# A change to a kernel

A Trainium2 kernel in raw Bass for eight cores. Each change is traced through the code before it is run; then its result is given, and at the end why.

## The inputs

The reference program's inputs, by name, type and shape, before any split over the cores:

~~~text
L0_attn_x: float32 [8, 2048, 2048]
L0_attn_Wi: float32 [128, 2048]
L0_attn_Wo: float32 [2048, 128]
L0_attn_A_log: float32 [128, 16]
L0_attn_Wb: float32 [16, 128]
L0_attn_Wc: float32 [16, 128]
L0_attn_Wdt: float32 [128, 128]
L0_attn_b_dt: float32 [128]
L0_attn_Wg: float32 [128, 2048]
L0_ffn_w_norm: float32 [2048]
L0_ffn_w_gv: float32 [16384, 2048]
L0_ffn_w_out: float32 [2048, 8192]
~~~

## The kernel

This version passes the check below. Parts that the changes do not touch are left out, as marked.

~~~python
import contextlib
import numpy as np
import concourse.bass as bass
import concourse.mybir as mybir
from concourse.bass_utils import run_bass_kernel_spmd
F32 = mybir.dt.float32
BF16 = mybir.dt.bfloat16
FP8 = mybir.dt.float8e4
FP16 = mybir.dt.float16
ALU = mybir.AluOpType
AF = mybir.ActivationFunctionType
AX = mybir.AxisListType
S = 2048
D = 2048
NSC = 128
KST = 16
H = 8192
TS = 512
NTS = S // TS
DC = D // 128
HC = H // 128
NT = S // 128
EPS = 1e-5
QB = 127.0
MAGIC = 12582912.0
RING = 4
NX = 4
NSTEP = NTS * KST
NHALF = 5
NU = 3
NO = 4
NW = 3
NSET = 2 * HC
GATE, VAL = 1, 0
PB, PD, PC, PA = range(4)
CH = (("P1", PA, "A11", "B11", True), ("P7", PD, "S3", "T3", True),
# ... lines 37 to 39 left out
AOP = {"A11": 0, "A12": 1, "A22": 2, "S1": 3, "S2": 4, "S3": 5, "S4": 6}
SUM, SSQ, MU, MU2, VAR, SD, RS, V1, V2, SD2, RI, GM, HM, RH, SR, SUMB = range(16)
def n_sign(jp, h, i):
    p = (0, 2, 1, 3)[i] if jp == 0 else i
    return 4 * (2 * jp + (h == VAL)) + p + 1
def n_wsum(jp, h, name):
    return 4 * (2 * jp + (h == VAL)) + {"S3": 1, "S1": 2, "S2": 3, "S4": 4}[name]
def n_prod(n, name):
    order = ("P1", "P2", "P7", "P6", "P4", "P3", "P5") if n == 0 else tuple(c[0] for c in CH)
    return 7 * n + order.index(name) + 1
def n_snap(n, name):
    return 4 * n + ("p1", "p7", "u2", "u4").index(name) + 1
def n_gate(n, v):
    return 2 * (n // 2) + v + 1
def front_loads():
    seq = [("wi",), ("wg",)] + [("xq", 0, c) for c in range(4)] + [("wo",)]
    g = [0]
    def act(n=1):
        for _ in range(n):
            if g[0] < 2 * HC - 2:
                seq.append(("act", g[0]))
                g[0] += 1
    def dve(keep=False):
        if g[0] < 2 * HC - (0 if keep else 2):
            seq.append(("keep" if keep else "dve", g[0]))
            g[0] += 1
    act(2)
    for t in range(NSTEP + 22):
        q, k = divmod(t, KST)
        if t < NSTEP and q + 1 < NTS and k in (1, 3, 5, 7):
            seq.append(("xq", q + 1, (k - 1) // 2))
        act(2 if t < NSTEP and t % 4 == 3 else 1)
        if t >= NSTEP + 8:
            dve()
    for _ in range(NTS):
        dve()
        act()
    while g[0] < 2 * HC - 2:
        act()
        dve()
    dve(True)
    dve(True)
    return seq
def half_loads():
    seq, o = [], 0
    for n in range(NSET):
        jp, s = divmod(n, 4)
        if n == 0:
            seq += [("gv", 0, VAL, i) for i in (0, 2, 1, 3)]
        for i in range(4):
            if s in (0, 2) or jp == HC // 2 - 1:
                if o < 4 * HC:
                    seq.append(("out", o))
                    o += 1
            elif jp + 1 < HC // 2:
                seq.append(("gv", jp + 1, GATE if s == 1 else VAL, i))
    return seq
G_TILES = [(j, h) for j in range(2, HC) for h in (1, 0)] + [(0, 0), (1, 0), (0, 1), (1, 1)]
def build_program():
    nc = bass.Bass("TRN2", target_bir_lowering=False)
    st = contextlib.ExitStack()
    def din(name, shape):
        return nc.dram_tensor(name, shape, F32, kind="ExternalInput").ap()
    xq = din("xq", [NTS, 4, 128, 4 * TS])
    xn = din("xn", [NT, 128, D])
    wiT = din("wiT", [128, DC * NSC])
    wgT = din("wgT", [128, DC * NSC])
    wdtT = din("wdtT", [NSC, NSC])
    wbT = din("wbT", [NSC, KST])
    wcT = din("wcT", [NSC, KST])
    woT = din("woT", [NSC, D])
    alog = din("alog", [NSC, KST])
    bdt = din("bdt", [NSC, 1])
    wnrep = din("wnrep", [128, D])
    wgvt = din("wgvt", [HC, 2, 128, DC * 128])
    woutT = din("woutT", [HC, 128, D])
    out = nc.dram_tensor("out", [NT, 128, D], F32, kind="ExternalOutput").ap()
    u_sp = nc.dram_tensor("u_sp", [NT, HC // 2, 128, 256], F32, kind="Internal").ap()
    y_sp = nc.dram_tensor("y_sp", [NSC, S], F32, kind="Internal").ap()
    wo_sp = nc.dram_tensor("wo_sp", [NSC, D], BF16, kind="Internal").ap()
    qo_sp = nc.dram_tensor("qo_sp", [HC, 128, D // 2], BF16, kind="Internal").ap()
    def sb(stack, name, shape, dt, side="left"):
        return stack.enter_context(nc.sbuf_tensor(name, shape, dt, side=side))
    def ps(stack, name, shape, dt=F32):
        return stack.enter_context(nc.psum_tensor(name, shape, dt))
    onesf = sb(st, "onesf", [128, 128], F32)
    identf = sb(st, "identf", [128, 128], F32)
    identb = sb(st, "identb", [128, 128], BF16)
    magn = sb(st, "magn", [128, 1], F32)
    magp = sb(st, "magp", [128, 1], F32)
    epsc = sb(st, "epsc", [128, 1], F32)
# ... lines 131 to 198 left out
    py = ps(pA, "py", [NSC, TS])
# ... lines 200 to 205 left out
    def sem(name):
        return st.enter_context(nc.semaphore(name))
# ... lines 208 to 243 left out
    FL = front_loads()
    FM = {what[:2] if what[0] in ("act", "dve", "keep") else what: m
          for m, what in enumerate(FL)}
    R0 = -(len(FL) - 2) % RING
    def rslot(m):
        return (R0 + m) % RING
    def rturn(m):
        return (m - (rslot(m) - R0) % RING) // RING + 1
    HL = half_loads()
    HM_ = {what: m for m, what in enumerate(HL)}
    def hslot(m):
        return (4 + m) % NHALF
    def hturn(m):
        return (m - (hslot(m) - 4) % NHALF) // NHALF + 1
    def hap(m):
        return ring[:, hslot(m) * 1024:(hslot(m) + 1) * 1024]
    def col(kind, i, n=1):
        return st1[:, kind * NT + i:kind * NT + i + n]
    def half(buf, q):
        return buf[:, (q % 2) * TS:(q % 2 + 1) * TS]
    def akb(t):
        return ak[:, (t % 3) * TS:(t % 3 + 1) * TS]
    def rs(i):
        return res[:, (i % NX) * D:(i % NX + 1) * D]
    def qbi(i):
        return qb[:, (i % 2) * D:(i % 2 + 1) * D]
    xbf = q1[:].bitcast(BF16)
    def xb(q, c):
        return xbf[:, (q * DC + 4 * c) * TS:(q * DC + 4 * c + 4) * TS]
    T_OF = (Ta, Tb)
    def bop(p, name):
        B = lambda kh, q: q1[:, ((2 * p + q) * DC + 8 * kh) * TS:
                             ((2 * p + q) * DC + 8 * kh + 8) * TS]
        if name[0] == "T" and name != "T4":
            i = int(name[1]) - 1
            return T_OF[p][:, i * 8 * TS:(i + 1) * 8 * TS]
        return {"B11": B(0, 0), "B12": B(0, 1), "T4": B(0, 1), "B21": B(1, 0),
                "B22": B(1, 1)}[name]
    def n_T(p, name):
        return 4 * p + {"T3": 1, "T1": 2, "T2": 3, "T4": 4}[name]
    def aop(jp, h, name):
        c = ((2 * jp + (h == VAL)) % NW * 7 + AOP[name]) * 1024
        return wop[:, c:c + 1024]
    def wsrc(jp, h, i):
        return wgvt[2 * jp + i // 2, h][:, (i % 2) * 1024:(i % 2 + 1) * 1024]
    def osrc(i):
        return woutT[i // 2][:, (i % 2) * 1024:(i % 2 + 1) * 1024]
    def n_wfree(jp, h):
        if h == GATE:
            return n_prod(4 * (jp - 2) + 3, "P5") if jp >= 2 else 0
        return n_prod(4 * (jp - 1) + 2, "P5") if jp >= 1 else 0
    def bank(h, b):
        c = ((0 if h == GATE else 4) + b) * TS
        return pvg[:, c:c + TS]
    def bank2(h, b):
        c = ((0 if h == GATE else 4) + b) * TS
        return pvg[:, c:c + 2 * TS]
    def snap_of(i):
        return sn[:, i * TS:(i + 1) * TS]
    def two(buf, v):
        return buf[:, 2 * v * TS:(2 * v + 2) * TS]
    def ubm(m):
        return ub[:, (m % NU) * 2 * TS:(m % NU + 1) * 2 * TS]
    def four(ap):
        return ap.rearrange("p (j t w) -> p j t w", j=2, t=4)
    def quarter(n, v):
        return 2 * ((n // 2) % 2) + v
# ... lines 311 to 317 left out
    def wq(j):
        return (qoa if j < HC // 2 else qob)[:, j % (HC // 2) * D:(j % (HC // 2) + 1) * D]
    def stc(m):
        return ring[:, (m % 3) * 1024:(m % 3 + 1) * 1024]
    def acc(i):
        return pvg[:, (i % 2) * D:(i % 2 + 1) * D]
    def lt(i):
        return ta32[:, (i % 2) * D:(i % 2 + 1) * D]
    def bk(ap, b):
        return ap[:, b * TS:(b + 1) * TS]
    def tile_step(t):
        now = divmod(t - 16, 8) if 16 <= t < 16 + NT * 4 else (None, None)
        old = divmod(t - 24, 8) if t >= 24 and (t - 24) % 8 < 6 and (t - 24) // 8 < NT // 2 else (
            None, None)
        return now, old
    LASTS = NSTEP + 22
    def sp_program(e):
# ... lines 335 to 341 left out
        for m, what in enumerate(HL):
            if 1 <= m <= 4:
                e.wait_ge(s_sign, n_sign(0, GATE, hslot(m)))
            elif m > 4:
                half_free(e, HL[m - NHALF])
            half_load(e, m, what)
        for m in range(len(HL) - NHALF, len(HL)):
            half_free(e, HL[m])
        e.wait_ge(s_pr, n_prod(NSET - 3, "P5"))
        for i in range(NO):
            e.wait_ge(ofree[i], 16 * (2 * HC // NO))
        e.dma_start(out=ta32[:, 0:S], in_=y_sp).then_inc(s_y0, 16)
        e.dma_start(out=wo2, in_=wo_sp).then_inc(s_y0, 16)
        for i in range(NU):
            e.wait_ge(ufree[i], 16 * sum(m % NU == i for m in range(NSET - 2)))
        load_u(e, 0)
        load_qo(e, 0)
        load_u(e, 1)
        load_u(e, 2)
        for b in range(1, 4):
            load_qo(e, b)
        e.wait_ge(s_pr, n_prod(NSET - 1, "P5"))
        load_qo(e, 4)
        load_qo(e, 5)
# ... lines 366 to 368 left out
        e.wait_ge(s_tr2, 2)
        e.wait_ge(s_mx, NSET)
        for i in range(NU):
            e.wait_ge(ufree[i], 16 * sum(m % NU == i for m in range(NSET)))
        for c in range(4, 8):
            load_u(e, c)
# ... lines 375 to 388 left out
    def half_free(e, what):
        if what[0] == "gv":
            e.wait_ge(s_sign, n_sign(*what[1:]))
        elif what[1] < 2 * HC:
            e.wait_ge(s_oabs, what[1] + 1)
        else:
            e.wait_ge(s_qo, what[1] - 2 * HC + 1)
    def half_load(e, m, what):
        e.dma_start(out=hap(m), in_=wsrc(*what[1:]) if what[0] == "gv"
                    else osrc(what[1] % (2 * HC))).then_inc(hfull[hslot(m)], 16)
    def load_u(e, m):
        i, c = divmod(m, 8)
        if m >= 3:
            e.wait_ge(s_q2, m - 2)
        e.dma_start(out=stc(m).rearrange("p (j w) -> p j w", j=4),
                    in_=u_sp[i, 4 * c:4 * c + 4].rearrange("j p w -> p j w")).then_inc(
                        ust[m % 3], 16)
    def load_qo(e, b):
        o = (qoa if b < 8 else qob)[:, b % 8 * 4 * D:(b % 8 + 1) * 4 * D]
        e.dma_start(out=o.bitcast(BF16).rearrange("p (j w) -> p j w", j=4),
                    in_=qo_sp[4 * b:4 * b + 4].rearrange("j p w -> p j w")).then_inc(qoin[b], 16)
    def load_ln(e, i):
        if i < 2:
            e.wait_ge(s_yr, 2)
        else:
            e.wait_ge(outd[i % 2], 16 * (i // 2))
        e.dma_start(out=lt(i), in_=xn[i]).then_inc(ltin[i % 2], 16)
    def pe_program(e):
# ... lines 417 to 431 left out
        def dt_mm(q):
            e.wait_ge(s_zb, q + 1)
            e.wait_ge(s_gs, q + 1)
            if q == 0:
                e.wait_ge(s_wdt, 2)
            e.matmul(pg[:], wdt_s[:], half(zbf, q), start=True, stop=True).then_inc(s_dtm, 1)
        def bcast(t, dst, c, done):
            q, k = divmod(t, KST)
            e.matmul(dst[:], wbc_b[:, c + k:c + k + 1].broadcast_to((NSC, 128)), half(zbf, q),
                     start=True, stop=True).then_inc(done, 1)
        def wo_mm(i, h):
            q = i // 4
            if i % 4 == 0 and h == 0:
                e.wait_ge(s_ybf, q + 1)
            if i == 0 and h == 0:
                m = FM[("wo",)]
                e.wait_ge(rfree[rslot(m)], rturn(m))
            if i or h:
                e.wait_ge(s_add, 2 * i + h)
            for c in range(2):
# ... lines 452 to 455 left out
        def trans(i, h):
            if h == 0:
                e.wait_ge(s_qb, i + 1)
            if i or h:
                e.wait_ge(s_q1, 2 * i + h)
            for k in range(8):
                r = e.transpose(ptr[:, k * 128:(k + 1) * 128],
                                qbi(i)[:, (8 * h + k) * 128:(8 * h + k + 1) * 128], identb[:])
            r.then_inc(s_ptr, 1)
# ... lines 465 to 472 left out
        for t in range(LASTS):
            q, k = divmod(t, KST)
            if t < NSTEP:
# ... lines 476 to 479 left out
                if t + 1 < NSTEP:
                    bcast(t + 1, pc, KST, s_pc)
                if k == 0 and q:
                    e.wait_ge(s_yf, q)
                e.matmul(py[:], identf[:], half(pk, t), start=(k == 0),
                         stop=(k == KST - 1)).then_inc(s_yacc, 1)
                if q + 1 < NTS:
                    if k in (2, 4, 6, 8):
                        zg_mm(q + 1, (k - 2) // 2)
                    elif k == 10:
                        dt_mm(q + 1)
            (g, s), (go, so) = tile_step(t)
            if g is not None:
                a, b = 2 * g, 2 * g + 1
                if s == 0:
                    wo_mm(a, 1)
                elif s == 1:
                    wo_mm(b, 0)
                elif s == 2:
                    wo_mm(b, 1)
                elif s == 7 and b + 1 < NT and (b + 1) % 4:
                    wo_mm(b + 1, 0)
            if go is not None:
                a, b = 2 * go, 2 * go + 1
                if 1 <= so < 5:
                    trans(*((a, 0), (a, 1), (b, 0), (b, 1))[so - 1])
            if t < NSTEP and k == KST - 1:
                wo_mm(4 * q, 0)
        for b in range(NTS):
            e.wait_ge(s_dg, b + 1)
            if b >= 2:
                e.wait_ge(s_c1, b - 1)
            e.matmul((pb, pc)[b % 2][:], onesf[:], dg[:, (b % 2) * TS:(b % 2 + 1) * TS],
                     start=True, stop=True).then_inc(s_cm, 1)
        e.wait_ge(s_red, 1)
        e.matmul(pwo[:, 0:1], onesf[:], red2[:, 0:1], start=True, stop=True).then_inc(s_tot, 1)
        e.wait_ge(s_c1, NTS)
        e.wait_ge(s_mean, 1)
        def product(n, x):
            jp, tp, h = n // 4, (n // 2) % 2, 1 - n % 2
            name, b, a, t2, first = CH[x]
            if name == "P1":
                if n >= 2:
                    e.wait_ge(s_yc, n - 1)
                    e.wait_ge(s_sn, n_snap(n - 2, "u4"))
                if n == 2 * HC // 2:
                    e.wait_ge(s_ord, 1)
            elif name == "P6":
                e.wait_ge(s_sn, n_snap(n, "p1"))
            elif name == "P5":
                e.wait_ge(s_sn, n_snap(n, "u2"))
            elif name == "P4":
                e.wait_ge(s_sn, n_snap(n, "p7"))
            elif n >= 2 and name == "P7":
                e.wait_ge(s_x, n - 1)
            if name == "P7" and n == NSET - 1:
                e.wait_ge(s_red2, 1)
            if tp == 0:
                if a[0] == "A":
                    e.wait_ge(s_sign, n_sign(jp, h, {"A11": 0, "A12": 1, "A22": 3}[a]))
                else:
                    e.wait_ge(s_wsum, n_wsum(jp, h, a))
            if t2[0] == "T" and jp == 0:
                e.wait_ge(s_T, n_T(tp, t2))
            w, m, o = aop(jp, h, a), bop(tp, t2), bank(h, b)
            for k in range(8):
                r = e.matmul(o, w[:, k * 128:(k + 1) * 128], m[:, k * TS:(k + 1) * TS],
                             start=(first and k == 0), stop=(k == 7), skip_group_check=not first)
            r.then_inc(s_pr, 1)
        def max_rows(g, h):
            n = NSET - 3 + 2 * g
            e.wait_ge(s_mx, 2 * (n // 2) + 2)
            for i in range(8):
                r = e.transpose(bank2(h, 0)[:, i * 128:(i + 1) * 128],
                                Mx[:, (8 * g + i) * 128:(8 * g + i + 1) * 128], identf[:])
            r.then_inc(s_tr2, 1)
        def rows(g, h):
            for k in (0, 1):
                e.wait_ge(s_dgs, 2 * g + k + 1)
                if k == 0:
                    e.wait_ge(s_x, NSET - 1 + g)
                    e.wait_ge(s_yc, NSET - 1 + g)
                o = bank2(h, 2 - 2 * k)
                for b in range(2):
                    r = e.matmul(o[:, b * TS:(b + 1) * TS], onesf[:],
                                 dg2[:, (2 * k + b) * TS:(2 * k + b + 1) * TS], start=True,
                                 stop=True)
                r.then_inc(s_rows, 1)
        for n in range(NSET):
            for x in ((0, 2, 1, 3, 4) if n == 0 else (0, 1, 2, 3, 4)):
                product(n, x)
            if n == NSET - 2:
                max_rows(0, VAL)
            if n == NSET - 1:
                product(n, 5)
                rows(0, GATE)
            else:
                product(n, 5)
                if n == HC - 1:
                    e.wait_ge(s_ored, 1)
                    e.matmul(bank(GATE, PC)[:, 0:1], onesf[:], red2[:, 1:2], start=True,
                             stop=True).then_inc(s_otot, 1)
            product(n, 6)
        def mm2_begin(i):
            if i < 8:
                if i == 0:
                    e.wait_ge(s_yr, 1)
                    e.wait_ge(s_s2b, 1)
                    e.wait_ge(s_y0, 32)
            if i == 1:
                e.wait_ge(s_yr, 2)
                e.wait_ge(s_s2b, 2)
            if i >= 2:
                e.wait_ge(s_rd, i - 1)
            for b in range(4):
                e.matmul(acc(i)[:, b * TS:(b + 1) * TS], yr[:, i * 128:(i + 1) * 128],
                         wo2[:, b * TS:(b + 1) * TS], start=True, stop=False)
        def mm2(i, c):
            e.wait_ge(s_q2, 8 * i + c + 1)
            for j in range(8 * c, 8 * c + 8):
                if i == 0 and j % 4 == 0:
                    e.wait_ge(qoin[j // 4], 16)
                w = wq(j)
                for b in range(4):
                    r = e.matmul(acc(i)[:, b * TS:(b + 1) * TS],
                                 q2c[(i % 2) * 8 + c][:, j % 8 * 128:(j % 8 + 1) * 128],
                                 w[:, b * TS:(b + 1) * TS], start=False, stop=(j == HC - 1))
            if c == 7:
                r.then_inc(s_mm2, 1)
        mm2_begin(0)
        mm2(0, 0)
        mm2(0, 1)
        max_rows(1, VAL)
        for c in range(4, 8):
            mm2(0, c - 2)
            if c == 5:
                rows(1, VAL)
        mm2(0, 6)
        mm2(0, 7)
# ... lines 619 to 624 left out
        for b in range(4):
            e.matmul(bk(acc(i), b), yr[:, i * 128:(i + 1) * 128], wo2[:, b * TS:(b + 1) * TS],
                     start=True, stop=False)
            for j in range(HC):
                if b == 0 and j % 8 == 0:
                    e.wait_ge(s_q2, 8 * i + j // 8 + 1)
                r = e.matmul(bk(acc(i), b), q2c[(i % 2) * 8 + j // 8][:, j % 8 * 128:(j % 8 + 1) * 128],
                             bk(wq(j), b), start=False, stop=(j == HC - 1))
            r.then_inc(s_lmm, 1)
    def dve_program(e):
        n_chain = [0]
        def done(r):
            n_chain[0] += 1
            r.then_inc(s_dve, 1)
            e.wait_ge(s_dve, n_chain[0])
        def mark(r):
            n_chain[0] += 1
            r.then_inc(s_dve, 1)
            return n_chain[0]
        def cast(what, o):
            m = FM[what]
            e.wait_ge(rfull[rslot(m)], 16 * rturn(m))
            e.tensor_copy(out=o, in_=rap[rslot(m)]).then_inc(rfree[rslot(m)], 1)
        def abs_tile(kind):
# ... lines 649 to 658 left out
            else:
                keep_n.append(mark(r))
        g_order = [(m, w[1]) for m, w in enumerate(FL) if w[0] in ("dve", "keep")]
        g_next, keep_n = [0], []
# ... lines 663 to 676 left out
        def dt_w(q):
            d = half(dt_s, q)
            e.wait_ge(s_ln, q + 1)
            e.tensor_add(out=d, in0=d, in1=sp2[:]).then_inc(s_dt, 1)
            e.wait_ge(s_dt, q + 1)
            e.tensor_mul(out=half(w_s, q), in0=d, in1=pz[:]).then_inc(s_w, 1)
        def mul_u(t):
            q = t // KST
            e.wait_ge(s_pb, t + 1)
            if t % KST == 0:
                e.wait_ge(s_w, q + 1)
            e.tensor_mul(out=half(uk, t), in0=half(w_s, q), in1=pb[:]).then_inc(s_uk, 1)
# ... lines 689 to 708 left out
        def y_out(q):
            e.wait_ge(s_yacc, 16 * q + 16)
            e.wait_ge(s_gs, q + 1)
            if q >= 1:
                e.wait_ge(s_ysp, 16 * (q + 1))
            e.tensor_mul(out=yf[:], in0=py[:], in1=half(gsil, q)).then_inc(s_yf, 1)
            e.wait_ge(s_yf, q + 1)
            if q >= 2:
                e.wait_ge(s_pwo, 2 * (4 * (q - 2) + 3) + 2)
            e.tensor_copy(out=half(ybf, q), in_=yf[:]).then_inc(s_ybf, 1)
        def add_res(i, h):
            r = rs(i)[:, h * 1024:(h + 1) * 1024]
            e.wait_ge(s_pwo, 2 * i + h + 1)
            if h == 0:
                e.wait_ge(xfull[i % NX], 16 * (i // NX + 1))
            e.scalar_tensor_tensor(out=r, in0=pwo[:], scalar=1.0, in1=r, op0=ALU.mult, op1=ALU.add,
                                   accum_out=col(SUMB if h else SUM, i)).then_inc(s_add, 1)
        def mean(i0):
            c = lambda k: col(k, i0, 2)
            e.wait_ge(s_add, 2 * i0 + 4)
            done(e.tensor_add(out=c(SUM), in0=c(SUM), in1=c(SUMB)))
            done(e.tensor_scalar_mul(out=c(MU), in0=c(SUM), scalar1=1.0 / D))
            done(e.tensor_mul(out=c(MU2), in0=c(MU), in1=c(MU)))
        def stats(i0):
            c = lambda k: col(k, i0, 2)
            e.wait_ge(s_sq, i0 + 2)
            e.scalar_tensor_tensor(out=c(VAR), in0=c(SSQ), scalar=1.0 / D, in1=c(MU2),
                                   op0=ALU.mult, op1=ALU.subtract).then_inc(s_var, 1)
        def stats2(i0):
            c = lambda k: col(k, i0, 2)
            e.wait_ge(s_rt, i0 + 1)
            done(e.reciprocal(out=c(RS), in_=c(SD)))
            done(e.tensor_mul(out=c(V1), in0=c(VAR), in1=c(RS)))
            e.tensor_mul(out=c(V2), in0=c(V1), in1=c(RS)).then_inc(s_v2, 1)
        g_marks = {}
        def g_of(i):
            if i == 0:
                e.wait_ge(s_wn, 16)
            e.wait_ge(s_sq, i + 1)
            done(e.scalar_tensor_tensor(out=rs(i), in0=rs(i), scalar=col(MU, i), in1=wnb[:],
                                        op0=ALU.subtract, op1=ALU.mult))
            g_marks[i] = mark(e.tensor_reduce(out=col(GM, i), in_=rs(i), axis=AX.X, op=ALU.max,
                                              apply_absolute_value=True))
        def scales(i0):
            c = lambda k: col(k, i0, 2)
            e.wait_ge(s_dve, g_marks[i0 + 1])
            e.wait_ge(s_rt, i0 + 2)
            done(e.reciprocal(out=c(RI), in_=c(SD2)))
            done(e.tensor_mul(out=c(RI), in0=c(RI), in1=c(RS)))
            done(e.tensor_mul(out=c(HM), in0=c(GM), in1=c(RI)))
            done(e.tensor_scalar_max(out=hcl[:, i0:i0 + 2], in0=c(HM), scalar1=EPS))
            done(e.reciprocal(out=c(RH), in_=hcl[:, i0:i0 + 2]))
            done(e.scalar_tensor_tensor(out=c(SR), in0=c(RH), scalar=QB, in1=c(RI), op0=ALU.mult,
                                        op1=ALU.mult))
        def round_up(i):
            e.tensor_scalar(out=rs(i), in0=rs(i), scalar1=col(SR, i), scalar2=MAGIC, op0=ALU.mult,
                            op1=ALU.add).then_inc(s_rnd, 1)
        def tsum(p, x):
            def sub(name, a, b):
                e.tensor_tensor(out=bop(p, name), in0=bop(p, a), in1=bop(p, b),
                                op=ALU.subtract).then_inc(s_T, 1)
            if x == 0:
                e.wait_ge(s_q1, 2 * (8 * p + 7) + 2)
                sub("T3", "B22", "B12")
            elif x == 1:
                sub("T1", "B12", "B11")
            elif x == 2:
                e.wait_ge(s_T, n_T(p, "T1"))
                sub("T2", "B22", "T1")
                e.wait_ge(s_T, n_T(p, "T2"))
            elif x == 3:
                sub("T4", "B21", "T2")
        dt_w(0)
        mul_u(0)
        for t in range(LASTS):
            q, k = divmod(t, KST)
            if t < NSTEP:
                scan(t)
                if q + 1 < NTS and k == 13:
                    dt_w(q + 1)
            (g, s), (go, so) = tile_step(t)
            if g is not None:
                a, b = 2 * g, 2 * g + 1
                if s == 0:
                    add_res(a, 0)
                elif s == 1:
                    add_res(a, 1)
                elif s == 2:
                    add_res(b, 0)
                elif s == 3:
                    add_res(b, 1)
                    mean(a)
                elif s == 4:
                    g_of(a)
                elif s == 5:
                    stats(a)
                    g_of(b)
                elif s == 6:
                    stats2(a)
                elif s == 7:
                    scales(a)
                    round_up(a)
            if go is not None and so == 0:
                round_up(2 * go + 1)
            if t < NSTEP:
                if k == KST - 1:
                    y_out(q)
            elif t >= NSTEP + 8:
                abs_tile("dve")
            if t == NSTEP + 3:
# ... lines 819 to 821 left out
                e.wait_ge(s_ybf, NTS)
            if t > NSTEP + 3 and t % 2 == 0 and t < NSTEP + 12:
                tsum(0, (t - NSTEP - 4) // 2)
        e.wait_ge(s_qb, NT)
# ... lines 826 to 854 left out
        def wsums(jp, h):
            A = lambda name: aop(jp, h, name)
            def tt(o, a, b, op):
                e.tensor_tensor(out=A(o), in0=a, in1=b, op=op, saturate=False).then_inc(s_wsum, 1)
# ... lines 859 to 867 left out
        def combine(n, v):
            h, m, q = 1 - n % 2, 2 * (n // 2) + v, quarter(n, v)
            p, snv, sgv = bank2(h, 2 * v), two(sn, v), two(sg, v)
            s_done = s_x if v == 0 else s_yc
            e.wait_ge(s_pr, n_prod(n, "P4" if v == 0 else "P5"))
            e.wait_ge(s_sn, n_snap(n, "u2" if v == 0 else "u4"))
            if h == GATE:
                if n >= 1:
                    e.wait_ge(s_mx, n_gate(n - 1, v))
                e.tensor_add(out=sgv, in0=p, in1=snv).then_inc(s_done, 1)
                e.wait_ge(s_done, n + 1)
                cc = c1b[:, q * TS:(q + 1) * TS].rearrange("p (b w) -> p b w", b=1).broadcast_to(
                    (128, 2, TS))
                o3 = sgv.rearrange("p (b w) -> p b w", b=2)
                e.scalar_tensor_tensor(out=o3, in0=o3, scalar=wsc[:, 2:3], in1=cc, op0=ALU.mult,
                                       op1=ALU.mult).then_inc(s_g, 1)
            else:
                o = ubm(m).rearrange("p (t j w) -> p j t w", j=2, t=4)
                if m >= NU:
                    e.wait_ge(ufree[m % NU], 16 * (m // NU))
                e.tensor_add(out=o, in0=four(p), in1=four(snv)).then_inc(s_done, 1)
                e.wait_ge(s_done, n + 1)
                e.wait_ge(s_silu, n_gate(n - 1, v))
                e.tensor_mul(out=o, in0=o, in1=four(sgv)).then_inc(s_u, 1)
        def largest(n, v):
            m, q = 2 * (n // 2) + v, quarter(n, v)
            o = Mx[:, q * TS:(q + 1) * TS].rearrange("p (t w) -> p t w", t=4)
            a = two(sg, v).rearrange("p (t j w) -> p j t w", j=2, t=4)
            e.wait_ge(s_ua, m + 1)
            if m < 2:
                e.wait_ge(s_mx0, 1)
            if n >= 4:
                e.wait_ge(s_mx, m - 3)
            done(e.tensor_max(out=o, in0=a[:, 0], in1=o))
            e.tensor_max(out=o, in0=a[:, 1], in1=o).then_inc(s_mx, 1)
        def mean_out():
            e.wait_ge(s_oabs, 2 * HC)
            e.tensor_reduce(out=red2[:, 1:2], in_=acco[:], axis=AX.X, op=ALU.add).then_inc(
                s_ored, 1)
            e.wait_ge(s_otot, 1)
            e.tensor_scalar(out=wsc[:, 3:4], in0=bank(GATE, PC)[:, 0:1], scalar1=1.0 / (H * D),
                            scalar2=EPS, op0=ALU.mult, op1=ALU.max).then_inc(s_ord, 1)
            e.wait_ge(s_ord, 1)
            done(e.reciprocal(out=wsc[:, 4:5], in_=wsc[:, 3:4]))
            e.tensor_scalar_mul(out=wsc[:, 5:6], in0=wsc[:, 3:4], scalar1=1.0 / QB).then_inc(
                s_so, 1)
        def max_cols(g, h):
            e.wait_ge(s_tr2, g + 1)
            e.tensor_reduce(out=hcl[:, 8 * g:8 * g + 8].rearrange("p (t w) -> p t w", w=1),
                            in_=bank2(h, 0).rearrange("p (t w) -> p t w", t=8), axis=AX.X,
                            op=ALU.max).then_inc(s_red2, 1)
        def out_scales(g):
            s = slice(8 * g, 8 * g + 8)
            c = lambda kind: col(kind, 8 * g, 8)
            e.wait_ge(s_red2, g + 1)
            done(e.tensor_mul(out=c2c[:, s], in0=hcl[:, s], in1=c1c[:, s]))
            done(e.tensor_scalar_max(out=c2c[:, s], in0=c2c[:, s], scalar1=EPS))
            done(e.reciprocal(out=hcl[:, s], in_=c2c[:, s]))
            done(e.scalar_tensor_tensor(out=hcl[:, s], in0=hcl[:, s], scalar=QB, in1=c1c[:, s],
                                        op0=ALU.mult, op1=ALU.mult))
            done(e.tensor_scalar(out=c2c[:, s], in0=c2c[:, s], scalar1=wsc[:, 5:6], scalar2=None,
                                 op0=ALU.mult))
            done(e.tensor_scalar_mul(out=c(V1), in0=c(RS), scalar1=2.0))
            done(e.scalar_tensor_tensor(out=c(V2), in0=c(MU), scalar=-1.0, in1=c(V1),
                                        op0=ALU.mult, op1=ALU.mult))
            done(e.reciprocal(out=c(HM), in_=c2c[:, s]))
            done(e.tensor_mul(out=c(HM), in0=c(HM), in1=c(V1)))
        def diags(g):
            if g:
                e.wait_ge(s_rows, 2)
            else:
                e.wait_ge(s_pr, n_prod(NSET - 3, "P5"))
            for k, ap in enumerate((hcl, col(HM, 0, NT))):
                for i in range(8):
                    r = e.tensor_scalar(out=dg2[:, (8 * k + i) * 128:(8 * k + i + 1) * 128],
                                        in0=identf[:], scalar1=ap[:, 8 * g + i:8 * g + i + 1],
                                        scalar2=None, op0=ALU.mult)
                r.then_inc(s_dgs, 1)
        def y_rows(g, h):
            e.wait_ge(s_rows, 2 * g + 2)
            e.wait_ge(s_y0, 32)
            e.tensor_mul(out=yr[:, 2 * g * TS:2 * (g + 1) * TS],
                         in0=ta32[:, 2 * g * TS:2 * (g + 1) * TS],
                         in1=bank2(h, 0)).then_inc(s_yr, 1)
        def quant(m):
# ... lines 953 to 960 left out
            done(e.tensor_tensor(out=u3, in0=u3, in1=sc, op=ALU.mult))
            if i >= 2 and c == 0:
                e.wait_ge(s_mm2, i - 1)
            if m in (0, 4):
                e.wait_ge(s_pr, n_prod(NSET - (3 if m < 4 else 1), "P5"))
            e.tensor_scalar(out=q2c[(i % 2) * 8 + c], in0=uc, scalar1=MAGIC, scalar2=-MAGIC,
                            op0=ALU.add, op1=ALU.add).then_inc(s_q2, 1)
        for i in (0, 2):
            a = ring[:, i * 1024:(i + 1) * 1024]
            e.tensor_scalar(out=a, in0=a, scalar1=wsc[:, 1:2], scalar2=MAGIC, op0=ALU.mult,
                            op1=ALU.add).then_inc(s_tsd, 1)
        wsums(0, GATE)
        for n in range(NSET):
            jp, s = divmod(n, 4)
            if n >= 1:
                combine(n - 1, 1)
            if s == 0 and n:
                wsums(jp, VAL)
            elif s == 3 and jp + 1 < HC // 2:
                wsums(jp + 1, GATE)
            if n == NSET - 1:
                diags(0)
            if n == 0:
                wsums(0, VAL)
            if n >= 1 and n % 2 == 0:
                largest(n - 1, 0)
            if n == NSET - 2:
                largest(n - 1, 1)
                max_cols(0, VAL)
            if n == NSET - 1:
                y_rows(0, GATE)
                quant(0)
                quant(1)
            combine(n, 0)
            if n == NSET - 2:
                out_scales(0)
            elif n >= 1 and n % 2 == 0:
                largest(n - 1, 1)
            if n == HC - 1:
                mean_out()
        combine(NSET - 1, 1)
        largest(NSET - 1, 0)
        largest(NSET - 1, 1)
        quant(2)
        quant(3)
        max_cols(1, VAL)
        out_scales(1)
        diags(1)
        for c in range(4, 8):
            quant(c)
            if c == 5:
                y_rows(1, VAL)
        def finish(i):
            c = lambda k: col(k, i)
            e.wait_ge(s_mm2, i + 1)
            e.wait_ge(s_lnt, i + 1)
            e.scalar_tensor_tensor(out=lt(i), in0=acc(i), scalar=c2c[:, i:i + 1], in1=lt(i),
                                   op0=ALU.mult, op1=ALU.add,
                                   accum_out=col(SUM, i)).then_inc(s_r2, 1)
            e.wait_ge(s_r2, i + 1)
            done(e.tensor_scalar_mul(out=c(MU), in0=c(SUM), scalar1=1.0 / D))
            done(e.tensor_mul(out=c(MU2), in0=c(MU), in1=c(MU)))
            e.wait_ge(s_rd, i + 1)
            e.scalar_tensor_tensor(out=c(VAR), in0=c(SSQ), scalar=1.0 / D, in1=c(MU2),
                                   op0=ALU.mult, op1=ALU.subtract).then_inc(s_var2, 1)
            e.wait_ge(s_sd2, i + 1)
            done(e.reciprocal(out=c(RS), in_=c(SD)))
            e.tensor_scalar(out=lt(i), in0=lt(i), scalar1=c(MU), scalar2=c(RS), op0=ALU.subtract,
                            op1=ALU.mult).then_inc(s_fin, 1)
        for i in range(NT - 1):
            for c in range(8):
                quant(8 * (i + 1) + c)
            if i < NT - 2:
                finish(i)
# ... lines 1035 to 1065 left out
    def act_program(e):
        n_chain = [0]
        def done(r):
            n_chain[0] += 1
            r.then_inc(s_act, 1)
            e.wait_ge(s_act, n_chain[0])
        g_order = [(m, w[1]) for m, w in enumerate(FL) if w[0] == "act"]
        g_next = [0]
        def abs_tile(n=1):
            for _ in range(n):
                if g_next[0] >= len(g_order):
                    return
                m, i = g_order[g_next[0]]
                g_next[0] += 1
                e.wait_ge(rfull[rslot(m)], 16 * rturn(m))
                e.activation(out=rap[rslot(m)], in_=rap[rslot(m)], func=AF.Abs,
                             accum_out=accg[:, i:i + 1]).then_inc(rfree[rslot(m)], 1)
        def xload(i):
            if i < NT:
                e.dma_start(out=rs(i), in_=xn[i]).then_inc(xfull[i % NX], 16)
        def zg_out(q):
            e.wait_ge(s_zg, q + 1)
            if q >= 2:
                e.wait_ge(s_pc, 16 * (q - 1))
            e.copy(out=half(zbf, q), in_=pz[:]).then_inc(s_zb, 1)
            if q >= 2:
                e.wait_ge(s_yf, q - 1)
            e.activation(out=half(gsil, q), in_=pg[:], func=AF.Silu).then_inc(s_gs, 1)
# ... lines 1094 to 1113 left out
        def square(i):
            e.wait_ge(s_add, 2 * i + 2)
            if i >= 1:
                e.wait_ge(s_sq, i)
            e.activation(out=sqj[:], in_=rs(i), func=AF.Square,
                         accum_out=col(SSQ, i)).then_inc(s_sq, 1)
        def root(i0, k):
            c = lambda kind: col(kind, i0, 2)
            e.wait_ge(s_v2 if k else s_var, i0 // 2 + 1)
            if i0 == 0 and k == 0:
                e.wait_ge(s_vconst, 4)
            e.activation(out=c(SD2 if k else SD), in_=c(V2 if k else VAR), func=AF.Sqrt,
                         bias=epsc[:]).then_inc(s_rt, 1)
        def round_down(i):
            e.wait_ge(s_rnd, i + 1)
            if i >= 2:
                e.wait_ge(s_ptr, 2 * (i - 2) + 2)
            e.activation(out=qbi(i), in_=rs(i), func=AF.Identity, bias=magn[:]).then_inc(s_qb, 1)
        def trans_out(i, h):
            ts, c0 = i // 4, (i % 4) * 128
            o = q1[:, (ts * DC + 8 * h) * TS:(ts * DC + 8 * h + 8) * TS].rearrange(
                "p (k w) -> p k w", k=8)[:, :, c0:c0 + 128]
            e.wait_ge(s_ptr, 2 * i + h + 1)
            e.copy(out=o, in_=ptr.ap().rearrange("p (k w) -> p k w", k=8)).then_inc(s_q1, 1)
# ... lines 1138 to 1142 left out
        for t in range(LASTS):
            q, k = divmod(t, KST)
            if t < NSTEP and q + 1 < NTS:
                if k == 10:
                    zg_out(q + 1)
                elif k == 11:
                    softplus(q + 1)
            abs_tile(2 if t < NSTEP and t % 4 == 3 else 1)
            (g, s), (go, so) = tile_step(t)
            if g is not None:
                if s == 6:
                    root(2 * g, 0)
                elif s == 7:
                    root(2 * g, 1)
                elif s == 2:
                    square(2 * g)
                elif s == 4:
                    square(2 * g + 1)
            if go is not None:
# ... lines 1162 to 1178 left out
        def sign(jp, h, i, a):
            o = aop(jp, h, ("A11", "A12", None, "A22")[i]) if i != 2 else wa21[:]
            if i == 2 and (jp, h) != (0, GATE):
                e.wait_ge(s_wsum, n_wsum(jp, h, "S1") - 4)
            if i == 0 and n_wfree(jp, h):
                e.wait_ge(s_pr, n_wfree(jp, h))
            e.activation(out=o, in_=a, func=AF.Sign, bias=magn[:], saturate=False).then_inc(
                s_sign, 1)
        n_scaled = [2]
        def tern(jp, h, i):
            n_scaled[0] += 1
            e.wait_ge(s_ts, n_scaled[0])
            sign(jp, h, i, hap(HM_[("gv", jp, h, i)]))
        def abs_out(i):
            m = HM_[("out", i)]
            e.wait_ge(hfull[hslot(m)], 16 * hturn(m))
            e.activation(out=hap(m), in_=hap(m), func=AF.Abs,
                         accum_out=acco[:, i:i + 1]).then_inc(s_oabs, 1)
        def store_out(i):
            e.wait_ge(s_qo, i + 1)
            e.dma_start(out=qo_sp[i // 2][:, (i % 2) * 512:(i % 2 + 1) * 512],
                        in_=qo_t[:, (i % NO) * 1024:(i % NO + 1) * 1024].bitcast(
                            BF16)).then_inc(ofree[i % NO], 16)
        def tern_out(i):
            m = HM_[("out", 2 * HC + i)]
            e.wait_ge(hfull[hslot(m)], 16 * hturn(m))
            if i == 0:
                e.wait_ge(s_so, 1)
            r = e.activation(out=hap(m), in_=hap(m), func=AF.Identity, scale=wsc[:, 4:5],
                             bias=magp[:])
            n_chain[0] += 1
            r.then_inc(s_act, 1)
            if i >= 1:
                store_out(i - 1)
            e.wait_ge(s_act, n_chain[0])
            if i >= NO:
                e.wait_ge(ofree[i % NO], 16 * (i // NO))
            e.activation(out=qo_t[:, (i % NO) * 1024:(i % NO + 1) * 1024], in_=hap(m),
                         func=AF.Sign, bias=magn[:], saturate=False).then_inc(s_qo, 1)
        SN = {"p1": (0, "P1", PA), "u2": (1, "P6", PA), "u4": (2, "P5", PA), "p7": (3, "P7", PD)}
        def snap(n, name):
            i, prod, b = SN[name]
            e.wait_ge(s_pr, n_prod(n, prod))
            if n >= 1:
                e.wait_ge(s_x if i < 2 else s_yc, n)
            e.copy(out=snap_of(i), in_=bank(1 - n % 2, b)).then_inc(s_sn, 1)
        def through(n, v):
            h, m, q = 1 - n % 2, 2 * (n // 2) + v, quarter(n, v)
            if h == GATE:
                e.wait_ge(s_g, n_gate(n, v))
                e.activation(out=two(sg, v), in_=two(sg, v), func=AF.Silu).then_inc(s_silu, 1)
            else:
                e.wait_ge(s_u, m + 1)
                e.dma_start(out=u_sp[4 * q:4 * q + 4, n // 4].rearrange("t p w -> p t w"),
                            in_=ubm(m).rearrange("p (t w) -> p t w", t=4)).then_inc(
                                ufree[m % NU], 16)
                e.activation(out=two(sg, v), in_=ubm(m), func=AF.Abs).then_inc(s_ua, 1)
        n_o = [0]
        def job(n, i):
            jp, s = divmod(n, 4)
            if s in (0, 2) or jp == HC // 2 - 1:
                o = n_o[0]
                if o < 2 * HC:
                    abs_out(o)
                elif o < 4 * HC:
                    tern_out(o - 2 * HC)
                else:
                    return
                n_o[0] += 1
            elif jp + 1 < HC // 2:
                tern(jp + 1, GATE if s == 1 else VAL, i)
        for x, i in enumerate((0, 2, 1, 3)):
            if i % 2 == 0:
                e.wait_ge(s_tsd, i // 2 + 1)
            else:
                e.wait_ge(s_ts, i // 2 + 1)
            sign(0, GATE, i, ring[:, i * 1024:(i + 1) * 1024])
        for n in range(NSET):
            snap(n, "p1")
            if n >= 1:
                through(n - 1, 0)
            if n == 0:
                tern(0, VAL, 0)
                tern(0, VAL, 2)
            else:
                snap(n, "p7")
                job(n, 0)
                through(n - 1, 1)
            if n == 0:
                snap(n, "p7")
                tern(0, VAL, 1)
            snap(n, "u2")
            if n == 0:
                tern(0, VAL, 3)
                job(n, 0)
            job(n, 1)
            job(n, 2)
            job(n, 3)
            if n == NSET - 2:
                store_out(2 * HC - 1)
            if n == NSET - 1:
                rows_out(e, 0, GATE)
            snap(n, "u4")
        through(NSET - 1, 0)
        through(NSET - 1, 1)
        def scale_ln(i):
            e.wait_ge(ltin[i % 2], 16 * (i // 2 + 1))
            e.activation(out=lt(i), in_=lt(i), func=AF.Identity, scale=col(V1, i),
                         bias=col(V2, i)).then_inc(s_lnt, 1)
        rows_out(e, 1, VAL)
        def finish(i):
            e.wait_ge(s_r2, i + 1)
            e.activation(out=acc(i), in_=lt(i), func=AF.Square,
                         accum_out=col(SSQ, i)).then_inc(s_rd, 1)
            e.wait_ge(s_var2, i + 1)
            e.activation(out=col(SD, i), in_=col(VAR, i), func=AF.Sqrt,
                         bias=epsc[:]).then_inc(s_sd2, 1)
        for i in range(NT - 1):
            scale_ln(i)
            if i < NT - 2:
                finish(i)
        i, c = NT - 1, lambda k: accg[:, k:k + 1]
        scale_ln(i)
        for b in range(4):
            if b == 0:
                finish(i - 1)
            e.wait_ge(s_lr2, b + 1)
            e.activation(out=bk(acc(i), b), in_=bk(lt(i), b), func=AF.Square,
                         accum_out=c(4 + b)).then_inc(s_lsq, 1)
        e.wait_ge(s_lvar, 1)
        e.wait_ge(s_lsq, 4)
        e.activation(out=c(12), in_=c(7), func=AF.Sqrt, scale=1.0 / D, bias=c(11)).then_inc(
            s_lsd, 1)
# ... lines 1312 to 1317 left out
    def rows_out(e, g, h):
        e.wait_ge(s_rows, 2 * g + 1)
        if g == 0:
            e.wait_ge(s_silu, NSET)
        e.copy(out=s2b[:, 2 * g * TS:2 * (g + 1) * TS], in_=bank2(h, 2)).then_inc(s_s2b, 1)
    def pool_program(e):
# ... lines 1324 to 1336 left out
        def decay(t):
            q, k = divmod(t, KST)
            if t == 0:
                e.wait_ge(s_nega, 1)
            if k == 0:
                e.wait_ge(s_dt, q + 1)
            if t >= 3:
                e.wait_ge(s_st, t - 2)
            e.tensor_scalar(out=akb(t), in0=half(dt_s, q), scalar1=nega[:, k:k + 1], scalar2=1.0,
                            op0=ALU.mult, op1=ALU.add).then_inc(s_ak, 1)
        decay(0)
        decay(1)
        for t in range(LASTS):
            q, k = divmod(t, KST)
            if t < NSTEP and q + 1 < NTS and k in (1, 3, 5, 7):
                c = (k - 1) // 2
                m = FM[("xq", q + 1, c)]
                e.wait_ge(rfull[rslot(m)], 16 * rturn(m))
                e.tensor_copy(out=xb(q + 1, c), in_=rap[rslot(m)]).then_inc(rfree[rslot(m)], 1)
            if t + 2 < NSTEP:
                decay(t + 2)
            if k == 1 and 0 < q <= NTS:
                e.wait_ge(s_yf, q)
                e.dma_start(out=y_sp[:, (q - 1) * TS:q * TS], in_=yf[:]).then_inc(s_ysp, 16)
        e.wait_ge(s_mean, 1)
        def scale(a):
            e.tensor_scalar(out=a, in0=a, scalar1=wsc[:, 1:2], scalar2=MAGIC, op0=ALU.mult,
                            op1=ALU.add).then_inc(s_ts, 1)
        def scale_half(jp, h, i):
            m = HM_[("gv", jp, h, i)]
            e.wait_ge(hfull[hslot(m)], 16 * hturn(m))
            scale(hap(m))
        for i in (1, 3):
            scale(ring[:, i * 1024:(i + 1) * 1024])
        for i in (0, 2, 1, 3):
            scale_half(0, VAL, i)
        e.memset(Mx[:], 0.0).then_inc(s_mx0, 1)
        for jp in range(1, HC // 2):
            for h in (GATE, VAL):
                for i in range(4):
                    scale_half(jp, h, i)
# ... lines 1378 to 1388 left out
def kernel(L0_attn_x, L0_attn_Wi, L0_attn_Wo, L0_attn_A_log, L0_attn_Wb,
# ... lines 1390 to 1394 left out
    B = x.shape[0]
# ... lines 1396 to 1407 left out
    for b in range(B):
# ... lines 1409 to 1411 left out
        m["xn"] = f(x[b]).reshape(NT, 128, D)
        in_maps.append(m)
    res = run_bass_kernel_spmd(nc, in_maps, core_ids=list(range(B)))
    out = np.empty((B, S, D), np.float32)
# ... lines 1416 to 1419 left out
~~~

## The check

Each version is built for the chip and then run in the instruction-level simulator with its race detector on. The run must end, and the outputs must be finite and agree with the reference within bounds. A version can fail by a data race, a semaphore race, a deadlock, NaN or inf, wrong values, a read of memory that it has not written, or a refusal by the build. The simulator fills memory that was never written with NaN and refuses most reads of bytes that still belong to an earlier tile.

## Change 1, to the kernel above

~~~diff
--- before.py
+++ after.py
@@ -80,19 +80,26 @@
     dve(True)
     dve(True)
     return seq
+ABS_SETS = 44
+def out_jobs(n):
+    if n >= NSET - 4:
+        return 2
+    if n % 2:
+        return 0
+    if n == ABS_SETS - 2:
+        return 2 * HC - 6 * (ABS_SETS // 2 - 1)
+    return 6 if n < ABS_SETS else 3
 def half_loads():
     seq, o = [], 0
     for n in range(NSET):
         jp, s = divmod(n, 4)
         if n == 0:
             seq += [("gv", 0, VAL, i) for i in (0, 2, 1, 3)]
-        for i in range(4):
-            if s in (0, 2) or jp == HC // 2 - 1:
-                if o < 4 * HC:
-                    seq.append(("out", o))
-                    o += 1
-            elif jp + 1 < HC // 2:
-                seq.append(("gv", jp + 1, GATE if s == 1 else VAL, i))
+        for i in range(out_jobs(n)):
+            seq.append(("out", o))
+            o += 1
+        if s in (1, 3) and jp + 1 < HC // 2:
+            seq += [("gv", jp + 1, GATE if s == 1 else VAL, i) for i in range(4)]
     return seq
 G_TILES = [(j, h) for j in range(2, HC) for h in (1, 0)] + [(0, 0), (1, 0), (0, 1), (1, 1)]
 def build_program():
@@ -522,7 +529,7 @@
                 if n >= 2:
                     e.wait_ge(s_yc, n - 1)
                     e.wait_ge(s_sn, n_snap(n - 2, "u4"))
-                if n == 2 * HC // 2:
+                if n == ABS_SETS:
                     e.wait_ge(s_ord, 1)
             elif name == "P6":
                 e.wait_ge(s_sn, n_snap(n, "p1"))
@@ -575,7 +582,7 @@
                 rows(0, GATE)
             else:
                 product(n, 5)
-                if n == HC - 1:
+                if n == ABS_SETS - 1:
                     e.wait_ge(s_ored, 1)
                     e.matmul(bank(GATE, PC)[:, 0:1], onesf[:], red2[:, 1:2], start=True,
                              stop=True).then_inc(s_otot, 1)
@@ -996,7 +1003,7 @@
                 out_scales(0)
             elif n >= 1 and n % 2 == 0:
                 largest(n - 1, 1)
-            if n == HC - 1:
+            if n == ABS_SETS - 1:
                 mean_out()
         combine(NSET - 1, 1)
         largest(NSET - 1, 0)
@@ -1234,19 +1241,20 @@
                                 ufree[m % NU], 16)
                 e.activation(out=two(sg, v), in_=ubm(m), func=AF.Abs).then_inc(s_ua, 1)
         n_o = [0]
-        def job(n, i):
+        def jobs(n, part):
             jp, s = divmod(n, 4)
-            if s in (0, 2) or jp == HC // 2 - 1:
+            k = out_jobs(n)
+            first = (k + 2) // 3
+            for i in range(first) if part == 0 else range(first, k):
                 o = n_o[0]
                 if o < 2 * HC:
                     abs_out(o)
-                elif o < 4 * HC:
+                else:
                     tern_out(o - 2 * HC)
-                else:
-                    return
                 n_o[0] += 1
-            elif jp + 1 < HC // 2:
-                tern(jp + 1, GATE if s == 1 else VAL, i)
+            if s in (1, 3) and jp + 1 < HC // 2:
+                for i in (0,) if part == 0 else (1, 2, 3):
+                    tern(jp + 1, GATE if s == 1 else VAL, i)
         for x, i in enumerate((0, 2, 1, 3)):
             if i % 2 == 0:
                 e.wait_ge(s_tsd, i // 2 + 1)
@@ -1262,7 +1270,7 @@
                 tern(0, VAL, 2)
             else:
                 snap(n, "p7")
-                job(n, 0)
+                jobs(n, 0)
                 through(n - 1, 1)
             if n == 0:
                 snap(n, "p7")
@@ -1270,10 +1278,8 @@
             snap(n, "u2")
             if n == 0:
                 tern(0, VAL, 3)
-                job(n, 0)
-            job(n, 1)
-            job(n, 2)
-            job(n, 3)
+                jobs(n, 0)
+            jobs(n, 1)
             if n == NSET - 2:
                 store_out(2 * HC - 1)
             if n == NSET - 1:
~~~

### Trace

**Step 1, the diff by hunk.**
- `out_jobs(n)` and `ABS_SETS = 44`: new schedule of the woutT half-tiles per set.
- `half_loads()`: a set's "out" entries come from `out_jobs(n)`, then its four "gv" entries. This alters HL, HM_, `hslot`, `hturn` and the `hfull` counts.
- PE `product`: the wait on `s_ord` moves from n = 64 to n = 44.
- PE main loop: the `s_ored` wait and the one-column matmul into `bank(GATE, PC)` move from n = 63 to n = 43.
- DVE: `mean_out()` moves from n = 63 to n = 43 (`red2`, `wsc` columns 3 to 5, `s_ored`, `s_ord`, `s_so`).
- ACT: `job(n, i)` becomes `jobs(n, part)` and its calls are replaced. `store_out(2 * HC - 1)` stays at n = 126.

**Step 2, totals.** HC = 64, NSET = 128. Even n from 0 to 40 give 21 × 6 = 126. n = 42 gives 128 - 6 × 21 = 2, so the abs pass ends there with 128. Even n from 44 to 122 give 40 × 3 = 120. n = 124, 125, 126 and 127 give 2 each, 8 in all. The total is 256 = 4 * HC, so every half-tile is loaded twice as before. `tern_out` indices reach 127, and the dropped `return` is not needed.

**Step 3, does ACT consume HL in HL's order?** For n = 0, HL is gv VAL 0, 2, 1, 3, then outs 0 to 5. ACT runs `tern` 0, 2, 1, 3, then `jobs(0, 0)` with first = 8 // 3 = 2, then the other four. At n = 1 there are no outs, and gv GATE 0 in part 0 is followed by 1, 2, 3 in part 1. At n = 44, k = 3 and first = 5 // 3 = 1: one out, then two. Odd sets with outs are only 125 and 127, where jp = 31 and there is no gv. Each set's order matches HL, and Pool's `scale_half` order over gv is unchanged, so `n_scaled` still agrees.

**Step 4, ring slots.** m = 0 to 4 map to slots 4, 0, 1, 2, 3. HL[0..3] are gv and HL[4] is out 0, as before. For m = 5 (out 1, slot 4) SP runs `half_free(e, HL[0])`, which waits for `n_sign(0, VAL, 0)`, the read of that slot by Sign. For an abs tile it waits `s_oabs >= o + 1`, and for a second-pass tile `s_qo >= i + 1`, each posted by the last reader. Reuse of a slot and the next increment of its `hfull` thus follow the previous consumer. This closes for overwrites and for the semaphore counts.

**Step 5, the mean at n = 43.** Question: is `bank(GATE, PC)` free when the one-column matmul writes it? Set 43 is VAL (1 - 43 % 2 = 0); the GATE banks hold set 42. DVE runs `combine(42, 1)`, the reader of banks 2 and 3, at n = 43, and waits on its `s_done` before going on. It then runs `combine(43, 0)` and `mean_out()`, whose reduce posts `s_ored`. PE waits for `s_ored` before that matmul. The next GATE set is 44, and its P1 waits for `s_ord`, posted by the `tensor_scalar` that reads the column. The bank is safe on both sides.

Question: can these waits form a cycle? `mean_out` waits `s_oabs >= 128`. ACT issues the last abs at n = 42 (k = 2, first = 1, one in each part), before any set-43 snap. PE stands before product(43, 6), so P4 of set 43 is already issued and `combine(43, 0)` can finish. `tern_out(0)` comes at n = 44 and waits for `s_so`. Before that, ACT needs snap p1 and p7 of set 44, which need `s_ord`; DVE posts `s_ord` without set 44. No cycle is found here.

**Step 6, the second pass through a middle set.** At n = 44 ACT runs `tern_out(0)`, then 1 and 2. Each `tern_out(i)` issues `store_out(i - 1)`, which waits `s_qo >= i`, already produced by an earlier instruction on ACT. `qo_t` slot i % 4 is guarded by `ofree[i % NO] >= 16 * (i // NO)`; for i = 4 that is 16, from store 0, issued within `tern_out(1)`. This holds.

**Step 7, the last sets.** After n = 122, 120 second-pass tiles are done, so `s_qo` reaches 120 (i = 0 to 119).
- n = 124: i = 120, 121; `s_qo` reaches 122.
- n = 125: i = 122, 123; `s_qo` reaches 124.
- n = 126: i = 124, 125; `s_qo` reaches 126.
- n = 127: i = 126, 127 are due.

The untouched lines after `jobs(n, 1)` read `if n == NSET - 2: store_out(2 * HC - 1)`, so ACT calls `store_out(127)` at n = 126. Its first line is `e.wait_ge(s_qo, i + 1)`, a wait for 128.

Question: can anything else raise `s_qo` to 128? The only printed increment is `.then_inc(s_qo, 1)` on the Sign activation in `tern_out`, an ACT instruction. The two missing ones, for i = 126 and 127, stand later in ACT's own program, in `jobs(127, 0)` and `jobs(127, 1)`. ACT has its own in-order stream, and the Trainium skill's PSUM page describes its queue as strict FIFO. The wait therefore stands at 126 with its producers behind it.

In the old schedule `job` finished at n = 125 (62 × 4 + 8 = 256), so `s_qo` was 128 by then; the spread over four sets breaks that.

**Step 8, what follows the stall.** ACT never reaches `snap(126, "u4")`, which follows `store_out`. DVE's `combine(126, 1)` waits on it, and SP's `half_free` for the last tiles never passes. PE, DVE and SP all stop. Part of `sp_program` and the body of `wsums` are left out, but neither can help: the awaited increments come from ACT's later instructions.

**Step 9, weighing.** The ring order, the bank of the mean and the `qo_t` slots close, and no earlier race shows in the printed lines. The self-wait in `store_out(127)` is certain on every schedule. The forecast is a hang at the end of set 126.

Verdict before the run: it deadlocks (chance of passing: 3 in 100).

### Result

The version deadlocked.

~~~text
DeadlockException: Deadlock detected!
simulate(): machine quiescent with 5 timeline(s) still parked — deadlock:
  Core 0: ACT waits for an instruction of its own.
  Core 0: ACT is stuck at I-23046 (EventSemaphore, just before kernel.py:1206): qo (Sem168) is 126 and must be >= 128. ACT I-23065 (Activation, kernel.py:1223) would add 1, but comes 19 instructions after this wait, on the same engine; 1 more instruction would add to it.
  Core 0: DVE is stuck at I-17766 (EventSemaphore, just before kernel.py:884): sn (Sem178) is 507 and must be >= 508. ACT I-23050 (TensorCopy, kernel.py:1231) would add 1, but comes 4 instructions after I-23046, where ACT is stuck; 4 more instructions would add to it.
  Core 0: SP is stuck at I-25227 (EventSemaphore): qo (Sem168) is 126 and must be >= 127. ACT I-23065 (Activation, kernel.py:1223) would add 1, but comes 19 instructions after I-23046, where ACT is stuck; 1 more instruction would add to it.
  Core 0: PE is stuck at I-9319 (EventSemaphore, just before kernel.py:553): sn (Sem178) is 507 and must be >= 509. ACT I-23050 (TensorCopy, kernel.py:1231) would add 1, but comes 4 instructions after I-23046, where ACT is stuck; 4 more instructions would add to it.
  Core 0: PL is stuck at I-23887 (EventSemaphore, just before kernel.py:1386): fin (Sem230) is 0 and must be >= 1. DVE I-17936 (TensorScalarPtr, kernel.py:1035) would add 1, but comes 170 instructions after I-17766, where DVE is stuck; 14 more instructions would add to it.
~~~

## Trying a fix

Step 7 found this fault: `store_out(2 * HC - 1)` at n = 126 waits for qo >= 128, while `tern_out(126)` and `tern_out(127)` stand in set 127. That is ACT's wait at 126, with its producer 19 instructions later. The store must move behind `jobs(127, 1)`.

~~~diff
--- before.py
+++ after.py
@@ -1281,7 +1281,6 @@
                 jobs(n, 0)
             jobs(n, 1)
-            if n == NSET - 2:
+            if n == NSET - 1:
                 store_out(2 * HC - 1)
-            if n == NSET - 1:
                 rows_out(e, 0, GATE)
             snap(n, "u4")
~~~

Both missing increments now precede the wait for 128. The last store then lets SP pass `ofree` and load what DVE's `y_rows(0, GATE)` awaits through `s_y0`. ACT reaches that store without `combine(127, 0)`: its set 127 snaps need only set 126's combines and PE's products, so no cycle closes. Each `ofree` still totals 512. The remaining risk is left-out buffer placement: `tern_out` now overlaps set 127's early tail work, which the hang hid. Chance of passing: 88 in 100.

The patched version passed the check.

The run confirms that the store in set 127 closes the self-wait and that no second fault lay behind it in the simulator; the patched version was not run on a chip. It cures the fault: ACT still waits for 128, now behind both increments. All of `out_jobs` stays. Nothing of change 1 is given up: its schedule puts `tern_out(127)` in set 127, and SP's last `half_free` waits for that tile too, so the last store, SP's final `ofree` wait and the loads after it stand behind it in any case.

## Why change 1 failed

An engine cannot pass a wait whose increments it issues later itself. The rule comes from the code and the message. In the first kernel `job` used up all 256 tiles by n = 125, so the call pinned to n = 126 was safe. A chip would hang too: the Trainium skill's hang page lists an unsatisfiable set of semaphore waits as a cause.

The trace in hindsight. The forecast before the first run was right, and step 7 decided it. Step 8's chain matches the message as well: DVE lacks `n_snap(126, "u4")`. Its statement that PE, DVE and SP all stop holds; Pool parks too, on `fin`, in a wait whose lines are left out. Steps 4 to 6 named no second fault, and the passing run agrees with them in the simulator: the patched version leaves the slot order and the moved mean as they were, and shifts only the last store from `qo_t`.

To carry over. When work is respread over loop trips, recount the semaphore at every unchanged call pinned to a fixed trip, such as `store_out` at `NSET - 2`, and check that the producers on the same engine come before it.
